# A change to a kernel

A Trainium2 kernel in Tile. Each change is traced through the code before it is run; then its result is given, and at the end why.

## The inputs

From the reference program:

~~~python
kernel_name = 'mk_adaln_ffn_d1_seqx_r2_033c92'
~~~

The reference program's inputs, by name, type and shape:

~~~text
x: float32 [32, 128, 2048]
condB_codebook: float32 [32]
L0_cond_weight: float32 [2048, 2048]
L0_cond_scale_log: float32 [2048, 16, 1]
L0_cond_lora_A: float32 [64, 2048]
L0_cond_lora_B: float32 [2048, 64]
L0_ffn_W_base: float32 [2048, 2048]
L0_ffn_b_base: float32 [2048]
L0_ffn_A_w: float32 [16, 2048]
L0_ffn_B_w: float32 [2048, 16]
L0_ffn_router_w: float32 [8, 2048]
L0_ffn_cores: float32 [8, 16, 16]
~~~

## The kernel

This version passes the check below. Parts that the changes do not touch are left out, as marked.

~~~python
from contextlib import ExitStack
from itertools import chain
import concourse.bass as bass
import concourse.tile as tile
from concourse import mybir
from concourse.bass import ts
from concourse.masks import make_identity
from concourse._compat import with_exitstack
F32 = mybir.dt.float32
BF16 = mybir.dt.bfloat16
U16 = mybir.dt.uint16
I32 = mybir.dt.int32
AF = mybir.ActivationFunctionType
ALU = mybir.AluOpType
AX = mybir.AxisListType
PSUM = bass.MemoryType.PSUM
DRAM = bass.MemoryType.DRAM
P = 128
BIG = 3.0e38
LORA_SCALE = 32.0 / 64.0
MIX_SCALE = 32.0 / 16.0
NL = 5
def quantizer_tables(nc, work, const, psum, cb, index, beside):
    K = cb.shape[1]
    levels = K.bit_length() - 1
    assert K == 1 << levels == 32
    v = nc.vector
    def new(name, n=K):
        return work.tile([P, n], F32, name=name)
# ... lines 30 to 32 left out
    before = new("before")
# ... lines 34 to 39 left out
    def leaves():
        for d in range(levels):
            n, k = 1 << d, K >> (d + 1)
            node = t[:, k - 1 : k + (n - 1) * 2 * k : 2 * k].unsqueeze(2).to_broadcast([P, n, k])
            low = lo.rearrange("p (n c) -> p n c", n=n)[:, :, k : 2 * k]
            high = hi.rearrange("p (n c) -> p n c", n=n)[:, :, 0:k]
            yield v.tensor_tensor(low, low, node, ALU.max)
            yield v.tensor_tensor(high, high, node, ALU.min)
    beside = chain(beside, leaves())
    top, rtop = new("top", 1), new("rtop", 1)
    v.tensor_reduce(top, cb, AX.X, ALU.max, apply_absolute_value=True)
    next(beside, None)
    v.tensor_scalar(top, top, 1e-8, None, ALU.max)
    next(beside, None)
    v.reciprocal(rtop, top)
    next(beside, None)
    v.tensor_scalar(cb, cb, rtop, None, ALU.mult)
    next(beside, None)
    v.tensor_tensor(t[:, 0 : K - 1], cb[:, 0 : K - 1], cb[:, 1:K], ALU.add)
    next(beside, None)
    v.tensor_scalar(t[:, 0 : K - 1], t[:, 0 : K - 1], 0.5, None, ALU.mult)
    next(beside, None)
    own = new("own")
    v.transpose(own, t)
    next(beside, None)
    own = own[:, 0:1]
    same, rank = new("same"), new("rank")
    v.scalar_tensor_tensor(same, t, own, before, ALU.is_equal, ALU.mult)
    next(beside, None)
    v.scalar_tensor_tensor(same, t, own, same, ALU.is_lt, ALU.add)
    next(beside, None)
    some = new("some", 1)
    def row(out, total):
        wide = new(f"wide_{out.name}")
        v.tensor_copy(wide, total.to_broadcast([P, K]))
        next(beside, None)
        v.transpose(out, wide)
        next(beside, None)
    v.tensor_reduce(some, same, AX.X, ALU.add)
    next(beside, None)
    row(rank, some)
    v.scalar_tensor_tensor(same, rank, column, t, ALU.is_equal, ALU.mult)
    next(beside, None)
    mine = new("mine", 1)
    v.tensor_reduce(mine, same, AX.X, ALU.add)
    next(beside, None)
    neg_t = const.tile([P, K], F32, name="neg_t")
    minus = new("minus", 1)
    v.tensor_scalar(minus, mine, -1.0, 0.0, ALU.mult, ALU.add)
    next(beside, None)
    row(neg_t, minus)
    for _ in beside:
        pass
    v.scalar_tensor_tensor(lo, lo, mine, cb, ALU.is_le, ALU.mult)
    next(beside, None)
    v.scalar_tensor_tensor(lo, hi, mine, lo, ALU.is_gt, ALU.mult)
    next(beside, None)
    value = new("value", 1)
    v.tensor_reduce(value, lo, AX.X, ALU.add)
    next(beside, None)
    step = psum.tile([P, K], F32, name="step")
    row(step, value)
    rise = const.tile([P, NL], F32, name="rise")
    past = const.tile([P, NL], F32, name="past")
    v.tensor_copy(rise[:, 1:NL], step[:, 0 : NL - 1])
    v.tensor_tensor(rise[:, 0:1], step[:, 0:1], cb[:, 0:1], ALU.subtract)
    v.tensor_tensor(rise[:, 1:NL], step[:, 1:NL], rise[:, 1:NL], ALU.subtract)
    v.tensor_scalar(past, neg_t[:, 0:NL], -1.0, None, ALU.mult)
    return neg_t, step, rise, past
def exp_exact(nc, v, work, out, x, n):
    shape = list(x.shape)
    k, r, y, spare = (work.tile(shape, F32, name=f"exp_{a}{n}") for a in ("k", "r", "y", "spare"))
    bits = work.tile(shape, I32, name=f"exp_bits{n}")
    half = 1.5 * 2.0**23
    def fused(out, in0, scalar, in1, op0, op1):
        if v is nc.vector:
            v.scalar_tensor_tensor(out, in0, scalar, in1, op0, op1)
        else:
            v.tensor_scalar(spare, in0, scalar, None, op0)
            v.tensor_tensor(out, spare, in1, op1)
    yield v.tensor_scalar(x, x, -87.0, 88.0, ALU.max, ALU.min)
    yield v.tensor_scalar(k, x, 1.44269504088896341, half, ALU.mult, ALU.add)
    yield v.tensor_scalar(k, k, half, None, ALU.subtract)
    yield fused(r, k, -0.693359375, x, ALU.mult, ALU.add)
    yield fused(r, k, 2.12194440e-4, r, ALU.mult, ALU.add)
    yield v.tensor_scalar(y, r, 1.9875691500e-4, None, ALU.mult)
    for c in (1.3981999507e-3, 8.3334519073e-3, 4.1665795894e-2, 1.6666665459e-1, 5.0000001201e-1):
        yield fused(y, y, c, r, ALU.add, ALU.mult)
    yield v.tensor_tensor(y, y, r, ALU.mult)
    yield v.tensor_tensor(y, y, r, ALU.add)
    yield v.tensor_scalar(bits, k, 127.0, float(1 << 23), ALU.add, ALU.mult)
    yield fused(out, y, 1.0, bits.bitcast(F32), ALU.add, ALU.mult)
@with_exitstack
def adaln_ffn_kernel(
# ... lines 134 to 142 left out
    wbT: bass.AP,
    bias: bass.AP,
    raT: bass.AP,
    bwT: bass.AP,
    cores: bass.AP,
    outT: bass.AP,
):
    nc = tc.nc
    D, N = xT.shape
    NS, _, NM, _ = weight.shape
    NB = wbT.shape[0]
    OQ = wbT.shape[3]
    O = NB * OQ
    BC = OQ // 4
    NOB = O // P
    NI = D // P
    R = lora_A.shape[0]
    NRA = raT.shape[2]
    Q = bwT.shape[0]
    E = NRA - Q
    K = codebook.shape[0]
    T = K - 1
    F = NM * P
    RP = 32
    TG = 1024
    HT = TG // 2
    QT = TG // 4
    NG = N // TG
    NSUB = TG // P
    OUTER = [1, 5, 6, 2, 3, 7, 4]
    INNER = [1, 6, 5, 2, 7, 3, 4]
    slot = {m: i for i, m in enumerate(OUTER)}
    place = {m: i for i, m in enumerate((1, 2, 4, 5, 6, 3, 7))}
    NK = NS // 4
    HB = NK * 2
    strip = [j * NK + k for k in range(NK) for j in range(4)]
    const = ctx.enter_context(tc.tile_pool(name="const", bufs=1))
    dram = ctx.enter_context(tc.tile_pool(name="dram", bufs=1, space=DRAM))
    rac = const.tile([P, NS, RP], F32, name="rac")
    cb = const.tile([P, K], F32, name="cb")
    ident = const.tile([P, P], F32, name="ident")
    ones = const.tile([P, 1], F32, name="ones")
    stack = const.tile([P, RP], F32, name="stack")
    accs = [const.tile([P, HT], F32, name=f"accs_{h}") for h in range(2)]
    cores_sb = const.tile([P, 4, RP], F32, name="cores_sb")
    bw_sb = const.tile([P, NOB // 4, P], F32, name="bw_sb")
    def constants():
        make_identity(nc, ident)
        nc.gpsimd.memset(cores_sb, 0.0)
        nc.gpsimd.tensor_copy(ones, ident[:, Q : Q + 1])
        nc.gpsimd.tensor_copy(stack, ident[:, 0:RP])
# ... lines 194 to 203 left out
    wc_dram = [
        [dram.tile([P, 4, 4, BC], F32, name=f"wc_dram{g}{b}") for b in range(NB)] for g in range(NK)
    ]
    s_dram = dram.tile([7, 7, P, NK, OQ], F32, name="s_dram")
    UP = {1: 0, 2: 1, 7: 2, 4: 3}
    MORE = {5: 0, 6: 1, 3: 2}
    PAIRS = [(1, 2), (7, 4), (5, 6), (3,)]
    cols = {}
    def columns(g, b, up, more):
        cols[g, b] = {
            "up": up.rearrange("p (j b a c) -> p j b a c", j=4, b=2, a=2),
            "more": more.rearrange("p (j b a c) -> p j b a c", j=3, b=2, a=2),
        }
    def fetch(g, b, js=range(4), q=nc.sync):
        for j in js:
            ih, col = j // 2, j % 2
            q.dma_start(
                cols[g, b]["up"][:, ih::2, col],
                wc_dram[g][b][:, j].rearrange("p (h a) c -> p h a c", a=2),
            )
    def outer_w(v, g, b):
        up, more = cols[g, b]["up"], cols[g, b]["more"]
        def t(out, in0, in1, op):
            out, in0, in1 = (x.rearrange("p b a c -> p (b a c)") for x in (out, in0, in1))
            v.tensor_tensor(out, in0, in1, op)
        t(more[:, 0], up[:, 2], up[:, 3], ALU.add)
        t(more[:, 1], more[:, 0], up[:, 0], ALU.subtract)
        t(up[:, 2], up[:, 0], up[:, 2], ALU.subtract)
        t(more[:, 2], up[:, 1], more[:, 1], ALU.subtract)
    def inner_w(v, z, w11, w21, w12, w22):
        v.tensor_tensor(z[:, :, 0], w21, w22, ALU.add)
        v.tensor_tensor(z[:, :, 1], z[:, :, 0], w11, ALU.subtract)
        v.tensor_tensor(z[:, :, 3], w11, w21, ALU.subtract)
        v.tensor_tensor(z[:, :, 2], w12, z[:, :, 1], ALU.subtract)
    def some(g, b, ms):
        which, at = ("up", UP) if ms[0] in UP else ("more", MORE)
        return cols[g, b][which][:, at[ms[0]] : at[ms[0]] + len(ms)]
    def inner_some(v, g, b, ms, z):
        z = z.rearrange("p (o m c) -> p o m c", m=4, c=BC)
        y = some(g, b, ms)
        inner_w(v, z[:, 0 : len(ms)], *(y[:, :, c, a] for c in range(2) for a in range(2)))
        cols[g, b][ms] = z
    def put(g, b, ms, q=nc.sync):
        c = ts(b, BC)
        y, z = some(g, b, ms), cols[g, b][ms]
        step = slot[ms[-1]] - slot[ms[0]] or 1
        to = s_dram[slot[ms[0]] : slot[ms[-1]] + 1 : step].rearrange("k m p g o -> p k m g o")
        for n in range(len(ms)):
            q.dma_start(to[:, n, 1:3, g, c], y[:, n, 1])
            q.dma_start(to[:, n, 3:7, g, c], z[:, n])
        q.dma_start(to[:, :, 0, g, c], y[:, :, 0, 0])
    def last_outer(b):
        outer_w(nc.vector, NK - 1, b)
    def last_inner(b, ms, z):
        inner_some(nc.vector, NK - 1, b, ms, z)
    def last_put(b, *sets):
        for ms in sets:
            put(NK - 1, b, ms, nc.gpsimd)
    with ExitStack() as sa:
        sa.enter_context(tc.manual_schedule())
        lap = sa.enter_context(tc.tile_pool(name="lap", bufs=4))
        cl = sa.enter_context(tc.tile_pool(name="cl", bufs=1))
        xsp = sa.enter_context(tc.tile_pool(name="xsp", bufs=2))
        spool = sa.enter_context(tc.tile_pool(name="spool", bufs=2))
        wcp = sa.enter_context(tc.tile_pool(name="wcp", bufs=3))
        big1 = sa.enter_context(tc.tile_pool(name="big1", bufs=1))
        apool = sa.enter_context(tc.tile_pool(name="apool", bufs=3))
        ca = sa.enter_context(tc.tile_pool(name="ca", bufs=1))
        wpool = sa.enter_context(tc.tile_pool(name="wpool", bufs=2))
        zp = sa.enter_context(tc.tile_pool(name="zp", bufs=2))
        psum_t = sa.enter_context(tc.tile_pool(name="psum_t", bufs=1, space=PSUM))
        psum_d = sa.enter_context(tc.tile_pool(name="psum_d", bufs=1, space=PSUM))
        psum_m = sa.enter_context(tc.tile_pool(name="psum_m", bufs=3, space=PSUM))
        psum_a = sa.enter_context(tc.tile_pool(name="psum_a", bufs=2, space=PSUM))
        acc = [psum_a.tile([P, HT], F32, tag="acc", name=f"acc_{h}") for h in range(2)]
        scale = ca.tile([P, NS, NM], F32, name="scale")
        rscale = ca.tile([P, NS, NM], F32, name="rscale")
        lora_BT_sb = ca.tile([2 * R, 2, 4, P], F32, name="lora_BT_sb")
        strips = {}
        def load_w(i, n=1):
            w = wpool.tile([P, NM, P], F32, tag="w", name=f"w_{i}")
            for h in range(n):
                m = ts(h, NM // n)
                nc.sync.dma_start(w[:, m], weight[strip[i]][:, m])
            strips.setdefault(i, {})["w"] = w
        def load_la(i, q=nc.sync):
            la = lap.tile([2 * R, P], F32, tag="la", name=f"la_{i}")
            for h in range(2):
                q.dma_start(la[h * R : h * R + R], lora_A[:, ts(strip[i], P)])
            strips.setdefault(i, {})["la"] = la
        def delta(i, f):
            d = psum_d.tile([P, NM // 2, P], F32, tag="d", name=f"d_{i}_{f}")
            for n in range(4):
                for h in range(2):
                    rows = slice(h * R, h * R + R)
                    nc.tensor.matmul(
                        d[:, 4 * h + n, :], lora_BT_sb[rows, f, n, :], strips[i]["la"][rows],
                        start=True, stop=True,
                    )
            strips[i]["d"] = d
        def half(i, f, t):
            return strips[i][t][:, ts(f, NM // 2), :]
        def new_a(i):
            strips[i]["a"] = apool.tile([P, NM, P], F32, tag="a", name=f"a_{i}")
        def lora_part(i, f):
            w = half(i, f, "w")
            nc.vector.scalar_tensor_tensor(w, strips[i]["d"], LORA_SCALE, w, ALU.mult, ALU.add)
        def rescaled(i, f, v=nc.vector):
            w = half(i, f, "w")
            r = rscale[:, strip[i], ts(f, NM // 2)]
            v.tensor_tensor(w, w, r.unsqueeze(2).to_broadcast([P, NM // 2, P]), ALU.mult)
        mpool = sa.enter_context(tc.tile_pool(name="mpool", bufs=2))
        mpool0 = sa.enter_context(tc.tile_pool(name="mpool0", bufs=1))
        with tc.tile_pool(name="tables", bufs=1) as tables:
            index = tables.tile([P, K], F32, name="index")
# ... lines 319 to 321 left out
            log = tables.tile([P, NS * NM], F32, name="log")
# ... lines 323 to 328 left out
            load_la(0, nc.scalar)
            load_w(0, 2)
            new_a(0)
            load_w(1)
            for i in range(1, 3):
                load_la(i)
            flat, rflat = (a.rearrange("p s m -> p (s m)") for a in (scale, rscale))
            first_scales = exp_exact(nc, nc.vector, tables, flat[:, 0:NM], log[:, 0:NM], 0)
            neg_t, step, rise, past = quantizer_tables(nc, tables, const, psum_t, cb, index, first_scales)
            nc.vector.reciprocal(rflat[:, 0:NM], flat[:, 0:NM])
            nc.scalar.copy(strips[0]["a"].rearrange("p m i -> p (m i)"), cb[:, 0:1].to_broadcast([P, F]))
            for _ in exp_exact(nc, nc.gpsimd, tables, flat[:, NM:], log[:, NM:], 1):
                pass
            for f in range(2):
# ... lines 343 to 345 left out
        ypool = sa.enter_context(tc.tile_pool(name="ypool", bufs=1))
        big0 = sa.enter_context(tc.tile_pool(name="big0", bufs=1))
        lora_B_sb = zp.tile([P, NM, R], F32, tag="z", name="lora_B_sb")
        nc.sync.dma_start(lora_B_sb, lora_B.rearrange("(m p) r -> p m r", p=P))
        NST = NB // 2
        wb = []
        for b in range(NST):
            t = (big0, big1)[b].tile([P, NM, OQ], F32, tag="wb", name=f"wb_{b}")
# ... lines 354 to 357 left out
        ra_sb = cl.tile([P, NM, RP], F32, name="ra_sb")
        nc.vector.memset(ra_sb, 0.0)
        nc.sync.dma_start(ra_sb[:, :, 0:NRA], raT)
        raw = cl.tile([P, P], F32, name="raw")
        NC = 4
        CM = NM // NC
        stream = [(b, c) for b in range(NST, NB) for c in range(NC)] * (NS + 1)
        pieces = []
        def load_piece(q=nc.sync):
            if len(pieces) < len(stream):
                b, c = stream[len(pieces)]
                t = wcp.tile([P, CM, OQ], F32, tag="wbp", name=f"wbp_{len(pieces)}")
                q.dma_start(t, wbT[b][:, ts(c, CM), :])
                pieces.append(t)
        for _ in range(3):
            load_piece()
        taken = iter(range(len(stream)))
        def scaled(i, f):
            if f == 0:
                new_a(i)
            nc.scalar.mul(half(i, f, "a"), strips[i]["d"], LORA_SCALE)
        def normalize(i, f):
            w = half(i, f, "w")
            nc.gpsimd.tensor_tensor(w, w, half(i, f, "a"), ALU.add)
            rescaled(i, f, nc.gpsimd)
        def first_step(i):
            return 2 if i == 0 else 5 if i < 6 else 4
        def scalar_level(i, f, r, part):
            q, a = half(i, f, "w"), half(i, f, "a")
            if part == 0:
                strips[i]["sg"] = mpool0.tile([P, NM // 2, P], BF16, tag="sg", name=f"sg_{i}_{f}{r}")
                nc.scalar.activation(strips[i]["sg"], q, AF.Relu, bias=neg_t[:, r : r + 1])
            sg = strips[i]["sg"]
            if part == 1:
                nc.scalar.activation(sg, sg, AF.Sign)
            if part == 2 and r == 0:
                nc.scalar.activation(a, sg, AF.Identity, bias=cb[:, 0:1], scale=rise[:, 0:1])
            elif part == 2:
                strips[i]["lx"] = mpool0.tile([P, NM // 2, P], F32, tag="lx", name=f"lx_{i}_{f}")
                nc.scalar.activation(strips[i]["lx"], sg, AF.Copy, scale=rise[:, r : r + 1])
        def level(v, lv, i, f, r):
            v.tensor_scalar(lv, half(i, f, "w"), past[:, r : r + 1], rise[:, r : r + 1], ALU.is_gt, ALU.mult)
        def pool_levels(i, f):
            a = half(i, f, "a")
            lv = mpool0.tile([P, NM // 2, P], F32, tag="lv", name=f"lv_{i}_{f}")
            for r in range(1, first_step(i) - 1):
                level(nc.gpsimd, lv, i, f, r)
                nc.gpsimd.tensor_tensor(a, a, lv, ALU.add)
        def vector_level(i, f):
            strips[i]["lx"] = mpool0.tile([P, NM // 2, P], F32, tag="lx", name=f"lx_{i}_{f}")
            level(nc.vector, strips[i]["lx"], i, f, first_step(i) - 1)
        def last_level(i, f):
            a = half(i, f, "a")
            nc.gpsimd.tensor_tensor(a, a, strips[i]["lx"], ALU.add)
        def new_mask(i, r):
            return mpool.tile([P, F], BF16, tag="above", name=f"above_{i}_{r}")
        def raise_to(i, r, above, f, n):
            c = ts(f, F // n)
            q = strips[i]["w"].rearrange("p m i -> p (m i)")[:, c]
            a = strips[i]["a"].rearrange("p m i -> p (m i)")[:, c]
            nc.scalar.activation(above[:, c], q, AF.Relu, bias=neg_t[:, r : r + 1])
            nc.vector.copy_predicated(
                a, above[:, c].bitcast(U16), step[:, r : r + 1].to_broadcast([P, F // n])
            )
        def quantize(i, at):
            for r in range(first_step(i), T):
                raise_to(i, r, new_mask(i, r), 0, 1)
                for do in at.pop(r - first_step(i), []):
                    do()
            assert not at
        def straight_through(i):
            last = i == NS - 1
            n = 4 if last else 2
            for h in range(n):
                m = ts(h, NM // n)
                w, a = strips[i]["w"][:, m, :], strips[i]["a"][:, m, :]
                sc = scale[:, strip[i], m].unsqueeze(2).to_broadcast([P, NM // n, P])
                v = nc.vector if last else nc.gpsimd
                v.tensor_tensor(a, a, w, ALU.subtract)
                v.tensor_tensor(a, a, w, ALU.add)
                v.tensor_tensor(a, a, sc, ALU.mult)
        lora_c = cl.tile([2 * R, NB // 2, OQ], F32, name="lora_c")
        lora_r = cl.tile([R, RP], F32, name="lora_r")
        def lora_columns(pair):
            ps = psum_m.tile([P, OQ], F32, tag="m", name=f"lc_{pair}")
            for c in range(NC):
                t = [wb[pair][:, ts(c, CM), :], pieces[next(taken)]]
                for m in range(CM):
                    for h in range(2):
                        nc.tensor.matmul(
                            ps[h * R : h * R + R],
                            lora_B_sb[:, CM * c + m, :],
                            t[h][:, m, :],
                            start=c == 0 and m == 0,
                            stop=c == NC - 1 and m == CM - 1,
                            tile_position=(0, h * R),
                            skip_group_check=True,
# ... lines 455 to 457 left out
        def lora_router():
            ps = psum_m.tile([P, OQ], F32, tag="m", name="lc_r")
            for m in range(NM):
                nc.tensor.matmul(
                    ps[:R, :RP], lora_B_sb[:, m, :], ra_sb[:, m, :], start=(m == 0), stop=(m == NM - 1)
                )
            nc.scalar.mul(lora_r, ps[:R, :RP], LORA_SCALE)
        def low_rank(i, bs):
            for b in bs:
                rows = slice(b // NST * R, b // NST * R + R)
                nc.tensor.matmul(
                    strips[i][b], strips[i]["la"][rows], lora_c[rows, b % NST, :],
                    start=False, stop=True,
                )
        def multiply(i, b, c):
            if c == 0:
                strips[i][b] = psum_m.tile([P, OQ], F32, tag="m", name=f"m_{i}_{b}")
            ps = strips[i][b]
            t = wb[b][:, ts(c, CM), :] if b < NST else pieces[next(taken)]
            for m in range(CM):
                nc.tensor.matmul(
                    ps, strips[i]["a"][:, CM * c + m, :], t[:, m, :], start=c == 0 and m == 0, stop=False
                )
            if c == 0 and b == strip[i] % 4:
                nc.tensor.matmul(ps[:, ts(strip[i] // 4, BC)], ident, ident, start=False, stop=False)
            if b >= NST:
                load_piece(nc.scalar if i == NS - 1 else nc.sync)
        def multiply_router(i):
            ps = psum_m.tile([P, OQ], F32, tag="m", name=f"m_{i}_r")
            for m in range(NM):
                j = m % 4
                nc.tensor.matmul(
                    ps[RP * j : RP * j + RP, 0:P], ra_sb[:, m, :], strips[i]["a"][:, m, :],
                    start=m < 4, stop=m >= NM - 4 and j > 0, tile_position=(0, RP * j),
                    skip_group_check=True,
                )
            nc.tensor.matmul(
                ps[0:RP, 0:P], lora_r, strips[i]["la"][:R], start=False, stop=True,
                tile_position=(0, 0), skip_group_check=True,
            )
            strips[i]["r"] = ps
        def router_parts(i):
            nc.scalar.copy(raw, strips[i]["r"][:, 0:P])
        def router_sum(i):
            nc.tensor.matmul(strips[i]["r"][:, P : P + RP], raw, stack, start=True, stop=True)
        def keep(i, b):
            out = spool.tile([P, 4, BC], F32, tag="out", name=f"out_{i}_{b}")
            nc.scalar.copy(out.rearrange("p q c -> p (q c)"), strips[i][b])
            (nc.scalar if i == NS - 1 else nc.sync).dma_start(wc_dram[i // 4][b][:, i % 4], out)
        def keep_router(i):
            nc.scalar.copy(rac[:, strip[i], :], strips[i]["r"][:, P : P + RP])
        def load_route(i, h):
            for n in range(2):
                if i == NS - 1 and h == 1:
                    x = mpool.tile([P, F], BF16, tag="above", name=f"xs_{i}_{h}{n}").bitcast(F32)
                else:
                    x = xsp.tile([P, 2 * HT], F32, tag="xs", name=f"xs_{i}_{h}{n}")
                nc.sync.dma_start(x, xT[ts(strip[i], P), ts(2 * h + n, 2 * HT)])
                strips[i]["x", 2 * h + n] = x
        def route(i, h):
            for j in range(4):
                nc.tensor.matmul(
                    acc[h][RP * j : RP * j + RP],
                    rac[:, strip[i], :],
                    strips[i]["x", 2 * h + j // 2][:, ts(j % 2, HT)],
                    start=i == 0,
                    stop=i == NS - 1,
                    tile_position=(0, RP * j),
                    skip_group_check=True,
                )
        first = {}
        def first_fetch(h):
            g = NK - 1
            t = ypool.tile([P, 2048], F32, tag="up", name=f"first_{h}")
            z = ypool.tile([P, 1536], F32, tag="more", name=f"first_z_{h}")
            first[h] = (
                t[:, 0:1024].rearrange("p (b a k c) -> p b a k c", b=2, a=2, k=2),
                z[:, 0:1024].rearrange("p (o m c) -> p o m c", o=1, m=4),
            )
            for col in range(2):
                for k in range(2):
                    nc.gpsimd.dma_start(first[h][0][:, col, :, k], wc_dram[g][2 * h + k][:, col, 0:2])
        def first_make(h):
            y, z = first[h]
            y = y.rearrange("p b a k c -> p b a (k c)")
            inner_w(nc.gpsimd, z, *(y[:, c : c + 1, a] for c in range(2) for a in range(2)))
        def first_put(h):
            y, z = first[h]
            y = y.rearrange("p b a k c -> p b a (k c)")
            c = ts(h, 2 * BC)
            to = s_dram[slot[1]].rearrange("m p g o -> p m g o")
            nc.gpsimd.dma_start(to[:, 0, NK - 1, c], y[:, 0, 0])
            nc.gpsimd.dma_start(to[:, 1:3, NK - 1, c], y[:, 1])
            nc.gpsimd.dma_start(to[:, 3:7, NK - 1, c], z[:, 0])
        def late_columns():
            t = big0.tile([P, NM, OQ], F32, tag="wb", name="late").rearrange("p m o -> p (m o)")
# ... lines 554 to 559 left out
            for b in (0, 2):
                if b == 0:
                    z = ypool.tile([P, 2048], F32, tag="up", name="late_z0")
                    z = (z[:, 0:1024], z[:, 1024:2048], t[:, 7168:8192])
                else:
                    more = ypool.tile([P, 1536], F32, tag="more", name="late_z1")
                    z = ypool.tile([P, 2048], F32, tag="up", name="late_z2")
# ... lines 567 to 570 left out
                last_inner(b, (3,), z[2][:, 0:512])
                last_inner(b, (4,), z[2][:, 512:1024])
                last_put(b, (5, 6), (2, 7), (3,), (4,))
        LV = ((9, 11, 12), (13, 15, 16), (17, 19, 21))
        made = {5: [(0, 0)], 6: [(0, 1)], 7: [(0, 2)], 8: [(0, 3)], 9: [(1, 0)], 10: [(1, 1)],
                11: [(1, 2)], 12: [(1, 3)], 13: [(2, 0)], 14: [(2, 1)], 15: [(2, 2), (2, 3)]}
        def products(i, bs, c):
            for b in bs:
                multiply(i, b, c)
            if c == NC - 1:
                low_rank(i, bs)
        masks = [new_mask(0, r) for r in range(2)]
        for f in range(2):
            for r in range(2):
                raise_to(0, r, masks[r], f, 2)
        constants()
        for i in range(NS):
            at = {}
            def behind(r, f, *args):
                at.setdefault(r, []).append(lambda: f(*args))
            if i > 1:
                products(i - 2, (3, 1), NC - 1)
                route(i - 2, 0)
                behind(0, load_route, i - 2, 1)
                behind(5, keep, i - 2, 3)
                behind(6, keep, i - 2, 1)
            if i + 1 < NS:
                delta(i + 1, 0)
                if i > 0:
                    behind(3, load_w, i + 1)
                behind(7, scaled, i + 1, 0)
                behind(8, normalize, i + 1, 0)
                for r, f, parts in ((0, 0, LV[0]), (first_step(i + 1) - 1, 0, LV[1]), (0, 1, LV[2])):
                    for n, p in enumerate(parts):
                        behind(p, scalar_level, i + 1, f, r, n)
                behind(10, scaled, i + 1, 1)
                behind(11, normalize, i + 1, 1)
                behind(13, pool_levels, i + 1, 0)
                behind(19, last_level, i + 1, 0)
                behind(20, pool_levels, i + 1, 1)
                behind(22, vector_level, i + 1, 1)
                behind(23, last_level, i + 1, 1)
            if i > 0:
                behind(9, load_route, i - 1, 0)
                for c in range(2):
                    behind(2 + 3 * c, products, i - 1, (2, 0), c)
                if i + 1 < NS:
                    behind(7, delta, i + 1, 1)
                if i > 1:
                    behind(8, route, i - 2, 1)
                for c in range(2, NC):
                    behind(2 + 3 * c, products, i - 1, (2, 0), c)
                behind(13, multiply_router, i - 1)
                behind(14, keep, i - 1, 2)
                behind(15, keep, i - 1, 0)
                for c in range(NC - 1):
                    behind((16, 19, 21)[c], products, i - 1, (3, 1), c)
                behind(17, router_sum, i - 1)
                behind(22, keep_router, i - 1)
                behind(16, router_parts, i - 1)
                if i + 2 < NS:
                    behind(20, load_la, i + 2)
            else:
                behind(4, nc.vector.reciprocal, rflat[:, NM:], flat[:, NM:])
                behind(7, delta, i + 1, 1)
                behind(22, lora_columns, 0)
                behind(23, lora_columns, 1)
                behind(24, lora_router)
            for n, (g, b) in enumerate(made.get(i, [])):
                step_of = (4, 9, 12, 13, 17, 24, 25) if len(made[i]) == 1 else (
                    (4, 6, 8, 9, 10, 12, 13) if n == 0 else (17, 19, 21, 22, 23, 25, 26)
                )
                def begin(g, b):
                    columns(
                        g, b,
                        ypool.tile([P, 2048], F32, tag="up", name=f"up_{g}_{b}"),
                        ypool.tile([P, 1536], F32, tag="more", name=f"more_{g}_{b}"),
                    )
                    fetch(g, b)
                def inner_pair(g, b, ms):
                    z = zp.tile([P, 1024], F32, tag="z", name=f"z_{g}_{b}_{ms[0]}")
                    inner_some(nc.gpsimd, g, b, ms, z)
                behind((0, 14)[n], begin, g, b)
                r = step_of
                behind(r[0], outer_w, nc.gpsimd, g, b)
                behind(r[1], inner_pair, g, b, PAIRS[0])
                behind(r[1], inner_pair, g, b, PAIRS[1])
# ... lines 658 to 662 left out
                behind(r[6], put, g, b, PAIRS[3])
            quantize(i, at)
            straight_through(i)
        last = NS - 1
        products(last - 1, (3, 1), NC - 1)
        route(last - 1, 0)
        load_route(last - 1, 1)
        keep(last - 1, 3)
        keep(last - 1, 1)
        for h in range(2):
            first_fetch(h)
            first_make(h)
            first_put(h)
        for bs in ((2, 0), (3, 1)):
            for c in range(NC):
                products(last, bs, c)
                if bs[0] == 2 and c == 1:
                    route(last - 1, 1)
                    for h in range(2):
                        load_route(last, h)
            if bs[0] == 2:
                multiply_router(last)
                router_parts(last)
            for b in bs:
                keep(last, b)
            if bs[0] == 2:
                router_sum(last)
                keep_router(last)
                late_columns()
        for h in range(2):
            route(last, h)
        for h in range(2):
            nc.scalar.copy(accs[h], acc[h])
    ctx.enter_context(tc.manual_schedule())
    def pool(name, bufs=1, **kwargs):
        return ctx.enter_context(tc.tile_pool(name=name, bufs=bufs, reuse_waits="tile", **kwargs))
# ... lines 699 to 715 left out
    def load_x(tag, g, ih, th):
        x = (xpA if tag == "xA" else xp).tile([P, HB, HT], F32, tag=tag, name=f"{tag}_{g}_{ih}{th}")
        for h in range(2):
            c = ts(h, HB // 2)
            nc.sync.dma_start(x[:, c], xTr[:, ts(2 * ih + h, HB // 2), ts(2 * g + th, HT)])
        live[tag] = x
    def load_s(n):
        k, m = OUTER[n // 7 % 7], INNER[n % 7]
        s = stp.tile([P, NK, OQ], F32, tag="s", name=f"s_{n}")
        nc.sync.dma_start(s, s_dram[slot[k], place[m]])
        state["s", n] = s
    def blk(x, a, b):
        return x[:, a * NK : (a + 1) * NK, b * QT : (b + 1) * QT]
    def outer(out, in0, in1, piece):
        c = ts(piece, HB // 4)
        nc.vector.tensor_tensor(live[out][:, c], live[in0][:, c], live[in1][:, c], ALU.subtract)
    OPERAND = {1: "xA", 5: "xB", 6: "xC", 2: "xA", 3: "xB", 7: "xA", 4: "xC"}
    def inner(n, t):
        x = live[OPERAND[OUTER[n % 7]]]
        out = tp.tile([P, NK, QT], F32, tag=f"t{t}", name=f"t{t}_{n}")
        state["t", n, t] = out
        in0, in1 = {
            1: lambda: (blk(x, 0, 1), blk(x, 0, 0)),
            2: lambda: (blk(x, 1, 1), state["t", n, 1]),
            3: lambda: (blk(x, 1, 1), blk(x, 0, 1)),
            4: lambda: (state["t", n, 2], blk(x, 1, 0)),
        }[t]()
        nc.vector.tensor_tensor(out, in0, in1, ALU.subtract)
    KEY = {1: "a", 2: "a", 6: "b", 5: "c", 3: "c", 7: "d", 4: "e"}
    PER = HT // QT
    def new_z(n):
        o, m = n // 7, INNER[n % 7]
        state["z", o, KEY[m]] = ps_z.tile([P, NK, QT], F32, tag="z", name=f"z_{n}")
    def product(n):
        o, m = n // 7, INNER[n % 7]
        x = live[OPERAND[OUTER[o % 7]]]
        rhs = {1: (0, 0), 2: (1, 0), 3: (1, 1)}.get(m)
        rhs = blk(x, *rhs) if rhs else state["t", o, {4: 4, 5: 1, 6: 2, 7: 3}[m]]
        s = state["s", n]
        mixed = OUTER[o % 7] in MIXED
        more = m in (2, 3) or mixed and m in (7, 4)
        if not more:
            new_z(n)
        z = state["z", o, KEY[m]]
        for c in range(NK):
            for k in range(NK):
                nc.tensor.matmul(
                    z[:, c, :],
                    s[:, k, ts(c, P)],
                    rhs[:, k, :],
                    start=not more and k == 0 and c % PER == 0,
                    stop=k == NK - 1 and c % PER == PER - 1 and not (mixed and m in (2, 3)),
                    skip_group_check=True,
# ... lines 769 to 771 left out
    MIXED = {2: (0, 0), 3: (0, 1), 7: (1, 1), 4: (1, 2)}
    def mixture(n):
# ... lines 774 to 778 left out
        for turn in range(2):
            for i in range(4):
# ... lines 781 to 790 left out
                )
    def bufs(g):
        return {t: state.get((t, g)) for t in ("M1", "M5", "U2", "C12")}
    def new(t, g):
        state[t, g] = home[t].tile([P, HB, HT], F32, tag=t, name=f"{t}_{g}")
        return state[t, g]
    def temp(t, o):
        state[t, o] = up.tile([P, NK, QT], F32, tag=t, name=f"{t}_{o}")
        return state[t, o]
    def block(g, o, a, b, ps, how):
        kind = OUTER[o % 7]
        add = ALU.subtract if kind == 4 else ALU.add
# ... lines 803 to 815 left out
        else:
            c = cp.tile([P, NK, QT], F32, tag="c", name=f"c_{o}_{a}{b}")
            how(c)
            nc.gpsimd.tensor_tensor(dst, dst, c, add)
    def after(n):
# ... lines 821 to 851 left out
        elif m == 4:
# ... lines 853 to 855 left out
            )
    def join(t, g, parts):
        u = state["U2", g]
        m5 = state["M5", g]
        out = new("C12", g) if t == "C12" else m5
        for a in range(2):
            for b in range(2):
                nc.gpsimd.tensor_tensor(blk(out, a, b), blk(u, a, b), blk(m5, a, b), ALU.add)
    def logits(g):
        ps = ps_z.tile([P, 2 * NK, P], F32, tag="z", name=f"ra_{g}")
        for n in range(4):
            nc.tensor.matmul(ps[:, n], accs[g // 2][:, ts(n, P)], ident, start=True, stop=True)
        state["ra", g] = ps
    def softmax(g):
        ra = rp.tile([P, NSUB, NRA], F32, tag="ra", name=f"ra_sb_{g}")
# ... lines 871 to 874 left out
        stat = rp.tile([P, NSUB], F32, tag="stat", name=f"stat_{g}")
        nc.vector.tensor_reduce(stat, lg, AX.X, ALU.max)
        e = rp.tile([P, NSUB, E], F32, tag="e", name=f"e_{g}")
        nc.vector.tensor_tensor(e, lg, stat.unsqueeze(2).to_broadcast([P, NSUB, E]), ALU.subtract)
        nc.scalar.activation(e, e, AF.Exp)
        total = rp.tile([P, NSUB], F32, tag="total", name=f"total_{g}")
# ... lines 881 to 883 left out
        z = rp.tile([P, NSUB, E, Q], F32, tag="zt", name=f"zt_{g}")
# ... lines 885 to 892 left out
    def flip(g):
        z = state["zt", g]
        ps = ps_z.tile([P, NSUB, P], F32, tag="z", name=f"zt_ps_{g}")
        for j in range(NSUB):
            nc.tensor.transpose(ps[:, j], z[:, j, :], ident)
        nc.scalar.copy(z, ps)
    def mix(g):
        mx = rp.tile([P, 3, 3, QT], F32, tag="mx", name=f"mx_{g}")
        ps = ps_z.tile([P, 2, HT], F32, tag="z", name=f"mx_ps_{g}")
# ... lines 902 to 913 left out
    def store(t, g, ph, th, a, b):
        c = HB * ph + NK * a
        to = outr[:, c : c + NK, (2 * g + th) * HT + b * QT : (2 * g + th) * HT + (b + 1) * QT]
        nc.sync.dma_start(to, blk(state[t, g], a, b))
    def store_half(t, g, ph, th, a):
        c = HB * ph + NK * a
        nc.sync.dma_start(outr[:, c : c + NK, ts(2 * g + th, HT)], state[t, g][:, ts(a, NK)])
    def store_last(t, g, ph, th):
        c = HB * ph + NK
        for h in range(2):
            to = outr[:, c + 2 * h : c + 2 * h + 2, (2 * g + th) * HT : (2 * g + th) * HT + QT]
            nc.sync.dma_start(to, blk(state[t, g], 1, 0)[:, 2 * h : 2 * h + 2])
    early, late, last = {}, {}, {}
    def at(where, n, f, *args):
        where.setdefault(n, []).append((f, args))
    at(early, 4, lambda g: load_x("xC", g, 1, 1))
# ... lines 930 to 950 left out
    def last_fetch(b, t, q):
        buf = home[t].tile([P, 4096], F32, tag=t, name=f"last_{b}")
        columns(NK - 1, b, buf[:, 0:2048], buf[:, 2048:3584])
        fetch(NK - 1, b, q=q)
    NP = 49
# ... lines 956 to 963 left out
    zs = home["M5"].tile([P, 4096], F32, tag="M5", name="last_z")
    zs = [zs[:, ts(h, 1024)] for h in range(4)]
    zs += [cp.tile([P, 1024], F32, tag="c", name=f"last_z{h}") for h in range(2)]
# ... lines 967 to 970 left out
    for n, b in enumerate((1, 3)):
# ... lines 972 to 974 left out
        last_put(b, (2, 7), (3,), (4,))
    def do(where, n):
        for g in range(NG):
            for f, args in where.get(n - NP * g, []):
                f(g, *args)
# ... lines 980 to 1002 left out
):
    import numpy as np
    a = {k: np.asarray(v) for k, v in locals().items() if k != "np"}
    O, D = a["L0_cond_weight"].shape
# ... lines 1007 to 1022 left out
def kernel(**inputs):
# ... lines 1024 to 1029 left out
    for name, v in _layouts(**inputs).items():
        v = np.ascontiguousarray(v)
        arrays[f"in_{name}"] = v
        args.append(
            nc.dram_tensor(f"in_{name}", v.shape, mybir.dt.from_np(v.dtype), kind="ExternalInput").ap()
        )
    n, d = shape[0] * shape[1], shape[2]
    args.append(nc.dram_tensor("outT", (d, n), F32, kind="ExternalOutput").ap())
# ... lines 1038 to 1042 left out
~~~

## The check

Each version is built for the chip and then run in the instruction-level simulator with its race detector on. The run must end, and the outputs must be finite and agree with the reference within bounds. A version can fail by a data race, a semaphore race, a deadlock, NaN or inf, wrong values, a read of memory that it has not written, or a refusal by the build. The simulator fills memory that was never written with NaN and refuses most reads of bytes that still belong to an earlier tile. Tile gives a tile its slot at its first write; tiles of one tag take their slots in the order in which the code first writes them, while other ready work may be reordered; a deadlock over slots is found when the kernel is built.

## Change 1, to the kernel above

~~~diff
--- before.py
+++ after.py
@@ -8,7 +8,8 @@
 from concourse._compat import with_exitstack
 F32 = mybir.dt.float32
 BF16 = mybir.dt.bfloat16
-U16 = mybir.dt.uint16
+F8 = mybir.dt.float8e5
+U8 = mybir.dt.uint8
 I32 = mybir.dt.int32
 AF = mybir.ActivationFunctionType
 ALU = mybir.AluOpType
@@ -17,9 +18,10 @@
 DRAM = bass.MemoryType.DRAM
 P = 128
 BIG = 3.0e38
+GAIN = 2.0**126
 LORA_SCALE = 32.0 / 64.0
 MIX_SCALE = 32.0 / 16.0
-NL = 5
+NL = 4
 def quantizer_tables(nc, work, const, psum, cb, index, beside):
     K = cb.shape[1]
     levels = K.bit_length() - 1
@@ -85,7 +87,9 @@
     next(beside, None)
     neg_t = const.tile([P, K], F32, name="neg_t")
     minus = new("minus", 1)
-    v.tensor_scalar(minus, mine, -1.0, 0.0, ALU.mult, ALU.add)
+    v.tensor_scalar(minus, mine, 2.0, -GAIN, ALU.min, ALU.mult)
+    next(beside, None)
+    v.tensor_scalar(minus, minus, 0.0, None, ALU.add)
     next(beside, None)
     row(neg_t, minus)
     for _ in beside:
@@ -104,7 +108,7 @@
     v.tensor_copy(rise[:, 1:NL], step[:, 0 : NL - 1])
     v.tensor_tensor(rise[:, 0:1], step[:, 0:1], cb[:, 0:1], ALU.subtract)
     v.tensor_tensor(rise[:, 1:NL], step[:, 1:NL], rise[:, 1:NL], ALU.subtract)
-    v.tensor_scalar(past, neg_t[:, 0:NL], -1.0, None, ALU.mult)
+    v.tensor_scalar(past, neg_t[:, 0:NL], -1.0 / GAIN, None, ALU.mult)
     return neg_t, step, rise, past
 def exp_exact(nc, v, work, out, x, n):
     shape = list(x.shape)
@@ -312,7 +316,7 @@
             w = half(i, f, "w")
             r = rscale[:, strip[i], ts(f, NM // 2)]
             v.tensor_tensor(w, w, r.unsqueeze(2).to_broadcast([P, NM // 2, P]), ALU.mult)
-        mpool = sa.enter_context(tc.tile_pool(name="mpool", bufs=2))
+        mpool = sa.enter_context(tc.tile_pool(name="mpool", bufs=4))
         mpool0 = sa.enter_context(tc.tile_pool(name="mpool0", bufs=1))
         with tc.tile_pool(name="tables", bufs=1) as tables:
             index = tables.tile([P, K], F32, name="index")
@@ -380,13 +384,11 @@
             w = half(i, f, "w")
             nc.gpsimd.tensor_tensor(w, w, half(i, f, "a"), ALU.add)
             rescaled(i, f, nc.gpsimd)
-        def first_step(i):
-            return 2 if i == 0 else 5 if i < 6 else 4
         def scalar_level(i, f, r, part):
             q, a = half(i, f, "w"), half(i, f, "a")
             if part == 0:
                 strips[i]["sg"] = mpool0.tile([P, NM // 2, P], BF16, tag="sg", name=f"sg_{i}_{f}{r}")
-                nc.scalar.activation(strips[i]["sg"], q, AF.Relu, bias=neg_t[:, r : r + 1])
+                nc.scalar.activation(strips[i]["sg"], q, AF.Relu, bias=neg_t[:, r : r + 1], scale=GAIN)
             sg = strips[i]["sg"]
             if part == 1:
                 nc.scalar.activation(sg, sg, AF.Sign)
@@ -395,36 +397,36 @@
             elif part == 2:
                 strips[i]["lx"] = mpool0.tile([P, NM // 2, P], F32, tag="lx", name=f"lx_{i}_{f}")
                 nc.scalar.activation(strips[i]["lx"], sg, AF.Copy, scale=rise[:, r : r + 1])
-        def level(v, lv, i, f, r):
-            v.tensor_scalar(lv, half(i, f, "w"), past[:, r : r + 1], rise[:, r : r + 1], ALU.is_gt, ALU.mult)
+        def half_step(i):
+            return i - 1 in made
         def pool_levels(i, f):
             a = half(i, f, "a")
             lv = mpool0.tile([P, NM // 2, P], F32, tag="lv", name=f"lv_{i}_{f}")
-            for r in range(1, first_step(i) - 1):
-                level(nc.gpsimd, lv, i, f, r)
-                nc.gpsimd.tensor_tensor(a, a, lv, ALU.add)
-        def vector_level(i, f):
-            strips[i]["lx"] = mpool0.tile([P, NM // 2, P], F32, tag="lx", name=f"lx_{i}_{f}")
-            level(nc.vector, strips[i]["lx"], i, f, first_step(i) - 1)
+            v = nc.gpsimd
+            for r in range(1, NL - 1 if f == 0 or half_step(i) else NL):
+                v.tensor_scalar(lv, half(i, f, "w"), past[:, r : r + 1], rise[:, r : r + 1], ALU.is_gt, ALU.mult)
+                v.tensor_tensor(a, a, lv, ALU.add)
         def last_level(i, f):
             a = half(i, f, "a")
             nc.gpsimd.tensor_tensor(a, a, strips[i]["lx"], ALU.add)
         def new_mask(i, r):
-            return mpool.tile([P, F], BF16, tag="above", name=f"above_{i}_{r}")
+            return mpool.tile([P, F], F8, tag="above", name=f"above_{i}_{r}")
         def raise_to(i, r, above, f, n):
             c = ts(f, F // n)
             q = strips[i]["w"].rearrange("p m i -> p (m i)")[:, c]
             a = strips[i]["a"].rearrange("p m i -> p (m i)")[:, c]
-            nc.scalar.activation(above[:, c], q, AF.Relu, bias=neg_t[:, r : r + 1])
+            nc.scalar.activation(above[:, c], q, AF.Relu, bias=neg_t[:, r : r + 1], scale=GAIN, saturate=False)
             nc.vector.copy_predicated(
-                a, above[:, c].bitcast(U16), step[:, r : r + 1].to_broadcast([P, F // n])
+                a, above[:, c].bitcast(U8), step[:, r : r + 1].to_broadcast([P, F // n])
             )
         def quantize(i, at):
-            for r in range(first_step(i), T):
+            if half_step(i):
+                raise_to(i, NL - 1, new_mask(i, NL - 1), 1, 2)
+            for r in range(NL if i else 2, T):
                 raise_to(i, r, new_mask(i, r), 0, 1)
-                for do in at.pop(r - first_step(i), []):
+                for do in at.pop(r - NL, []):
                     do()
-            assert not at
+            assert not at, at
         def straight_through(i):
             last = i == NS - 1
             n = 4 if last else 2
@@ -508,8 +510,8 @@
             nc.scalar.copy(rac[:, strip[i], :], strips[i]["r"][:, P : P + RP])
         def load_route(i, h):
             for n in range(2):
-                if i == NS - 1 and h == 1:
-                    x = mpool.tile([P, F], BF16, tag="above", name=f"xs_{i}_{h}{n}").bitcast(F32)
+                if i >= NS - 2 and h == 1:
+                    x = mpool0.tile([P, 2 * HT], F32, tag=("lv", "lx")[n], name=f"xs_{i}_{h}{n}")
                 else:
                     x = xsp.tile([P, 2 * HT], F32, tag="xs", name=f"xs_{i}_{h}{n}")
                 nc.sync.dma_start(x, xT[ts(strip[i], P), ts(2 * h + n, 2 * HT)])
@@ -571,7 +573,6 @@
                 last_inner(b, (3,), z[2][:, 0:512])
                 last_inner(b, (4,), z[2][:, 512:1024])
                 last_put(b, (5, 6), (2, 7), (3,), (4,))
-        LV = ((9, 11, 12), (13, 15, 16), (17, 19, 21))
         made = {5: [(0, 0)], 6: [(0, 1)], 7: [(0, 2)], 8: [(0, 3)], 9: [(1, 0)], 10: [(1, 1)],
                 11: [(1, 2)], 12: [(1, 3)], 13: [(2, 0)], 14: [(2, 1)], 15: [(2, 2), (2, 3)]}
         def products(i, bs, c):
@@ -592,26 +593,26 @@
                 products(i - 2, (3, 1), NC - 1)
                 route(i - 2, 0)
                 behind(0, load_route, i - 2, 1)
-                behind(5, keep, i - 2, 3)
-                behind(6, keep, i - 2, 1)
+                behind(2, keep, i - 2, 3)
+                behind(3, keep, i - 2, 1)
             if i + 1 < NS:
                 delta(i + 1, 0)
                 if i > 0:
-                    behind(3, load_w, i + 1)
-                behind(7, scaled, i + 1, 0)
-                behind(8, normalize, i + 1, 0)
-                for r, f, parts in ((0, 0, LV[0]), (first_step(i + 1) - 1, 0, LV[1]), (0, 1, LV[2])):
+                    behind(1, load_w, i + 1, 2)
+                behind(4, scaled, i + 1, 0)
+                behind(4, normalize, i + 1, 0)
+                behind(10, scaled, i + 1, 1)
+                behind(10, normalize, i + 1, 1)
+                for r, f, parts in ((0, 0, (11, 12, 13)), (NL - 1, 0, (14, 15, 18)), (0, 1, (19, 20, 21))):
                     for n, p in enumerate(parts):
                         behind(p, scalar_level, i + 1, f, r, n)
-                behind(10, scaled, i + 1, 1)
-                behind(11, normalize, i + 1, 1)
-                behind(13, pool_levels, i + 1, 0)
+                behind(14, pool_levels, i + 1, 0)
                 behind(19, last_level, i + 1, 0)
-                behind(20, pool_levels, i + 1, 1)
-                behind(22, vector_level, i + 1, 1)
-                behind(23, last_level, i + 1, 1)
+                behind(21, pool_levels, i + 1, 1)
             if i > 0:
                 behind(9, load_route, i - 1, 0)
+                if i == NS - 1:
+                    behind(9, load_route, i - 1, 1)
                 for c in range(2):
                     behind(2 + 3 * c, products, i - 1, (2, 0), c)
                 if i + 1 < NS:
@@ -621,24 +622,24 @@
                 for c in range(2, NC):
                     behind(2 + 3 * c, products, i - 1, (2, 0), c)
                 behind(13, multiply_router, i - 1)
-                behind(14, keep, i - 1, 2)
-                behind(15, keep, i - 1, 0)
+                behind(16, keep, i - 1, 2)
+                behind(17, keep, i - 1, 0)
                 for c in range(NC - 1):
-                    behind((16, 19, 21)[c], products, i - 1, (3, 1), c)
-                behind(17, router_sum, i - 1)
-                behind(22, keep_router, i - 1)
-                behind(16, router_parts, i - 1)
+                    behind((17, 20, 22)[c], products, i - 1, (3, 1), c)
+                behind(19, router_sum, i - 1)
+                behind(23, keep_router, i - 1)
+                behind(18, router_parts, i - 1)
                 if i + 2 < NS:
                     behind(20, load_la, i + 2)
             else:
-                behind(4, nc.vector.reciprocal, rflat[:, NM:], flat[:, NM:])
+                behind(3, nc.vector.reciprocal, rflat[:, NM:], flat[:, NM:])
                 behind(7, delta, i + 1, 1)
                 behind(22, lora_columns, 0)
-                behind(23, lora_columns, 1)
-                behind(24, lora_router)
+                behind(24, lora_columns, 1)
+                behind(25, lora_router)
             for n, (g, b) in enumerate(made.get(i, [])):
-                step_of = (4, 9, 12, 13, 17, 24, 25) if len(made[i]) == 1 else (
-                    (4, 6, 8, 9, 10, 12, 13) if n == 0 else (17, 19, 21, 22, 23, 25, 26)
+                step_of = (3, 5, 10, 13, 17, 23, 25) if len(made[i]) == 1 else (
+                    (4, 6, 8, 9, 10, 12, 13) if n == 0 else (17, 19, 21, 22, 23, 24, 25)
                 )
                 def begin(g, b):
                     columns(
@@ -665,10 +666,12 @@
             straight_through(i)
         last = NS - 1
         products(last - 1, (3, 1), NC - 1)
-        route(last - 1, 0)
-        load_route(last - 1, 1)
+        for h in range(2):
+            route(last - 1, h)
         keep(last - 1, 3)
         keep(last - 1, 1)
+        for h in range(2):
+            load_route(last, h)
         for h in range(2):
             first_fetch(h)
             first_make(h)
@@ -676,10 +679,6 @@
         for bs in ((2, 0), (3, 1)):
             for c in range(NC):
                 products(last, bs, c)
-                if bs[0] == 2 and c == 1:
-                    route(last - 1, 1)
-                    for h in range(2):
-                        load_route(last, h)
             if bs[0] == 2:
                 multiply_router(last)
                 router_parts(last)
~~~

### Trace

1. The hunks in order:
 - Names: `U16` goes; `F8 = float8e5`, `U8` and `GAIN = 2**126` arrive; `NL` goes from 5 to 4.
 - `quantizer_tables`: `minus` becomes `min(mine, 2) * -GAIN`, then `+ 0.0`; `past` is divided by `GAIN`.
 - `mpool`: `bufs` 2 to 4, with masks now 1 byte per element.
 - `first_step`, `level` and `vector_level` go; `half_step` arrives. `scalar_level` and `raise_to` take `scale=GAIN`, the latter with `saturate=False` and a U8 mask.
 - `quantize`: starts at `NL`, or 2 for strip 0, with an optional half raise.
 - `load_route`: strips 14 and 15, h = 1, use `mpool0` tags `lv`/`lx`.
 - The schedule keys of `behind` move; the tail routes and loads move.

2. Sizes. `delta` fills indices `4*h+n` up to 7 of `NM // 2`, so NM = 16 and F = 2048. Masks were 2 × 2048 × 2 = 8192 bytes and are now 4 × 2048 × 1 = 8192 bytes. The new `xs` tile is `2*HT` = 1024 fp32 = 4096 bytes; `lv` and `lx` are 8 × 128 × 4 = 4096 bytes. No pool grows.

3. Does the scaled comparison still mean q > t? The bias is -t·2^126 and the input is scaled by 2^126, an exact power of two. The Trainium skill's ScalarE page gives `func(scale * in + bias)` as one fused multiply-add. Equality gives +0. For t = 0 the product `0 * -GAIN` is -0, which with q = -0 could leave the sign bit set and a nonzero mask byte; the added `tensor_scalar(minus, minus, 0.0, None, ALU.add)` makes it +0. A huge filler threshold is limited to 2, so the bias stays at -2^127, which is finite. If |q| ≥ 4 the product overflows to an infinity of the right sign, added to a finite bias, so no NaN is formed.

4. The mask byte. A gap of 2^-26 gives 2^100, beyond e5m2's range. With `saturate=False` this becomes infinity, byte 0x7C, which is nonzero as U8. Negative gaps give 0 from Relu. A positive gap would have to be near 2^-143 to round to zero. The infinities are read only as U8 predicates in `copy_predicated`, whose data operand is `step`; none enters arithmetic. In `scalar_level` a bf16 value near 2^126 goes through `Sign` to 1 before any scale. Whether the builder takes `saturate` and a U8 mask cannot be read from the printed lines. The Trainium skill states no rule against a 1-byte SBUF output or predicate.

5. `past`: `neg_t * (-1/GAIN)` returns min(mine, 2) exactly, 2^-126 being a normal number. `rise` and `past` have columns 0 to 3, and the largest read is `rise[:, NL-1]` = column 3.

6. Is any level dropped or doubled? For f = 0: r = 0 by `scalar_level` part 2 writes `a`; `range(1, NL-1)` gives 1, 2 on Pool; r = 3 makes `lx`, added by `last_level`. For f = 1 without the half step, `range(1, 4)` gives 1, 2, 3. With it Pool does 1, 2 and `raise_to(i, 3, ..., 1, 2)` does r = 3 on the second half. `half_step(i)` is `i - 1 in made`, true for strips 6 to 16; `pool_levels` for strip i+1 asks the same function, so both sides agree. The rest run from 4 to 30. Strip 0 does 0, 1 through `masks` and then 2 to 30. Each threshold occurs once per half. `made` is bound before the first `quantize` call. In the half step only the written half of the mask is read.

7. Are all `at` keys popped? For i > 0, `r - NL` runs 0 to 26; for i = 0 it runs -2 to 26. The largest printed keys are 25, in `lora_router` and `r[6]`. Lines 658 to 662 are left out, but the step tuples end at 25 or less. `assert not at, at` is therefore satisfied by what is printed.

8. Strip i+1 inside trip i, by key: `load_w` 1, `scaled` f0 4, `normalize` f0 4, `delta` f1 7, `scaled` f1 10, `normalize` f1 10. `d_{i+1}_0` has its last read at 4, before `delta` f1 takes the single `d` buffer at 7; f1 is read at 10, before the next trip's delta. At key 1 `w_{i+1}` takes the slot of `w_{i-1}`, whose last user `straight_through(i-1)` is earlier. At 4 `a_{i+1}` takes the slot of `a_{i-2}`, last read by `products(i - 2, (3, 1), NC - 1)` at the head of the trip. In trip 0 the reciprocal at key 3 precedes its reader at 4.

9. `sg` has one buffer: parts at 11, 12, 13, then 14, 15, 18, then 19, 20, 21; each new tile follows the last read of the old. `lx` is written at 18 and read at 19. `pool_levels` f0 at 14 follows the base written at 13. At 21 the f1 base is registered before `pool_levels` f1, so it is issued first. The removed f1 `vector_level` and its `last_level` leave together, so no orphan `lx` read remains.

10. PSUM tag `m`, three buffers, order per strip 2, 0, r, 3, 1. In trip 8: `m_7_2` at key 2 takes `m_6_r`'s slot, read at key 23 of trip 7. `m_7_0` takes `m_6_3`, whose `keep` is registered earlier at the same key 2. `m_7_r` at 13 takes `m_6_1`, kept at 3. `m_7_3` at 17 takes `m_7_2`, kept at 16. `m_7_1` takes `m_7_0`, whose `keep` at 17 is registered before `products` at 17. Products of (2, 0) end at key 11, before both keeps. Router order is 13, 18, 19, 23. No allocation precedes its release in program order, so slots do not form a cycle.

11. Route tiles. In trip 15 `load_route(13, 1)` at 0 uses `xsp` after `route(13, 0)`; `route(13, 1)` at 8 precedes `load_route(14, 0)` at 9. `load_route(14, 1)` at 9 takes `lv` and `lx`, last used in trip 14 by keys 21 and 19; trip 15 prepares no strip 16. After the loop both `route(last - 1, h)` calls come before both `load_route(last, h)`, freeing `xsp` and `lv`/`lx`. `rac` for strip 14 is written at key 23 of trip 15, before those routes. The accumulation order by strip is kept.

12. `made` readers: trip 5 fetches b = 0 of group 0 at key 0; `keep(3, 0)` was at key 17 of trip 4. Trip 6 fetches b = 1 and `keep(3, 1)` was at key 3 of trip 5. `first_fetch` needs strips 12 and 13; `keep(13, 1)` is at key 3 of trip 15. The step tuples remain increasing, so the z tile order in the left-out lines keeps its sequence. `late_columns` and `lora_columns` are partly left out and unchanged.

13. Weighing: no ordering, slot, space or arithmetic fault was met. The riskiest new access is the infinite fp8 mask; it closes at `above[:, c].bitcast(U8)`, which uses it as a predicate only. The remaining risk is refusal of an operand, or a complaint about infinity on the way, neither supported by printed lines. The forecast is a pass.

Verdict before the run: it passes the check (chance of passing: 80 in 100).

### Result

The version passed the check. It also gave the right result on a Trainium2 chip.

## Why change 1 passed

A near version read memory that it had not written, or went out of bounds:

~~~text
RuntimeError: Attempt to read data for sbuf tensor rscale_133 (id: 16) accessed memory that's uninitialized
~~~

From that version to this one:

~~~diff
--- before.py
+++ after.py
@@ -633,5 +633,5 @@
                     behind(20, load_la, i + 2)
             else:
-                behind(4, nc.vector.reciprocal, rflat[:, NM:], flat[:, NM:])
+                behind(3, nc.vector.reciprocal, rflat[:, NM:], flat[:, NM:])
                 behind(7, delta, i + 1, 1)
                 behind(22, lora_columns, 0)
~~~

The closest break is the order of `rscale` in trip 0. The change brings `behind(8, normalize, i + 1, 0)` to key 4. `normalize` calls `rescaled`, which for strip 1 reads `rscale[:, strip[1], 0:8]`. Since `strip` starts 0, NK, ..., this lies in `rflat[:, NM:]`, not in the first NM columns inverted before the loop. Only `nc.vector.reciprocal, rflat[:, NM:], flat[:, NM:]` writes it.

Calls of one key run in the order they were appended, `for do in at.pop(...)`. `normalize` is appended in the `if i + 1 < NS` block, before the `else` that appends the reciprocal. With the reciprocal at key 4, as in the near version, the read is issued first and meets unwritten bytes: the message names `rscale_133` as uninitialized. The message does not print the reader, but the two versions differ only in where the reciprocal runs, and of the calls that this moves it past, `raise_to`, `scaled` and `normalize`, only `normalize` reads `rscale`. `behind(3, ...)` runs the write one step of the loop in `quantize` earlier.

In the earlier passing kernel, key 4 was enough because `normalize` stood at key 8. The rule comes from the code (append order) and the message. Tile orders a read after a write only when the write is traced first.

The trace in hindsight. Right for the right reason: step 8 decides it, "In trip 0 the reciprocal at key 3 precedes its reader at 4", though it does not say that equal keys would run in append order, with `normalize` first. Step 6 is false in "true for strips 6 to 16": the function holds for arguments 6 to 16, but trip 15 is the last, so the strips are 6 to 15. Step 3 is loose in "If |q| ≥ 4 the product overflows": the fused multiply-add it cites rounds once, so only the sum can overflow, and its conclusion that no NaN is formed stands. Step 13 ranks the fp8 mask as riskiest; the near run failed at `rscale` instead. Step 4 left open whether the builder takes `saturate=False` and a U8 mask, and step 13 whether infinity in the mask draws a complaint; the pass settles both, and the stated chip run agrees. Step 12 rested partly on left-out lines for z order.

To carry over. When a change moves a consumer to an earlier key of a keyed schedule, find the only writer of what it reads and check that the writer's key is smaller; on an equal key, compare the order in which the two calls are appended.
